# A change to a kernel

A Trainium2 kernel in raw Bass. Each change is traced through the code before it is run; then its result is given, and at the end why.

## The inputs

From the reference program:

~~~python
kernel_name = 'mk_recurrent_d1_jaxref_r4_34a3f0'
~~~

The reference program's inputs, by name, type and shape:

~~~text
L0_attn_x: float32 [4, 2048, 256]
L0_attn_Wq: float32 [256, 256]
L0_attn_bq: float32 [256]
L0_attn_Wk: float32 [256, 256]
L0_attn_bk: float32 [256]
L0_attn_Wv: float32 [256, 256]
L0_attn_bv: float32 [256]
L0_attn_gamma: float32 [1]
L0_ffn_w_gate: float32 [704, 256]
L0_ffn_w_up: float32 [704, 256]
L0_ffn_w_down: float32 [256, 704]
~~~

## The kernel

This version passes the check below. Parts that the changes do not touch are left out, as marked.

~~~python
from contextlib import ExitStack
import concourse.bass as bass
from concourse import mybir
from concourse.alu_op_type import AluOpType as ALU
ACT = mybir.ActivationFunctionType
AX = mybir.AxisListType
F32 = mybir.dt.float32
F16 = mybir.dt.float16
BF16 = mybir.dt.bfloat16
P = 128
D = 256
I = 704
BATCHES = 4
TOKENS = 2048
ROWS = BATCHES * TOKENS
PAIRS = ROWS // (2 * P)
PB = TOKENS // (2 * P)
BLK = 16
XB = D // BLK
HB = I // BLK
CH = I // 2
CB = CH // BLK
KD = D // P
NCH = 2 * I // P
LOCH = NCH // 2
GUR = 2 * I // P
R0 = (GUR + 1) // 2
RING = 12
GRING = 8
LEADA, LEADB, LEADT, LAGH, LAGE = 3, 2, 1, 2, PB
EPS_LN = 1e-5
EPS_SUM = 1e-6
TIE = 1.0 + 2.0 ** -22
BIG = 2.0 ** 22
CUT = 1.5 * BIG
XSCALE = 256.0
WTOP = 1024.0
HTOP = 256.0
MTOP = 1024.0
def build(nc, x, Wq, bq, Wk, bk, Wv, bv, gamma, w_gate, w_up, w_down, out):
    xf = x.rearrange("b c d -> (b c) d").rearrange("(u p j) d -> u p (j d)", p=P, j=2)
    of = out.rearrange("b c d -> (b c) d").rearrange("(u p j) d -> u p (j d)", p=P, j=2)
    with ExitStack() as ctx:
        def sb(name, shape, dt=F32):
            return ctx.enter_context(nc.sbuf_tensor(name, shape, dt))
        def ps(name, shape, dt=F32):
            return ctx.enter_context(nc.psum_tensor(name, shape, dt))
        def sem(name):
            return ctx.enter_context(nc.semaphore(name))
        GU = ps("GU", [P, 2, 2, 512])
        TR = ps("TR", [P, 2, 1024], F16)
        DS = ps("DS", [P, 512])
        G = ps("G", [P, 512])
# ... lines 54 to 92 left out
        xs2 = sb("xs2", [P, 2, 2 * XB], F16)
        xt = sb("xt", [P, 2 * D])
        xT = sb("xT", [P, 2 * D])
        xg = sb("xg", [P, 2 * D], F16)
# ... lines 97 to 148 left out
        DN = I + 64
        dn = [[wn[:, 2 * GUR * D + (2 * q + n) * DN:2 * GUR * D + (2 * q + n + 1) * DN] for n in range(2)]
              for q in range(2)]
        names = """consts ones gram_w w_in0 w_in1 w_in2 small_w x_in0 x_in1 stats aggr var_e rstd nb_d xs_done xhi xlo xamax xss_d xrr_d
        xs1_d xs2_d xt_d xT_d xw_d xg_d xhiq xloq x_tr x_ev gu_d sil_d h_d ham_d hss_d hrr_d hmx_d hbe_d
        hsp_d hs1_d hs2_d hun_d ht_d hT_d hw_d hg_d hhiq hloq hA_tr hB_tr hA_ev hB_ev down_d g_d s_d y_d o_d
# ... lines 155 to 158 left out
        S = {n: sem(n) for n in names}
        def wait(eng, name, value):
            if not (isinstance(value, int) and value <= 0):
                eng.wait_ge(S[name], value)
        def wait_apart(eng, name, value):
            eng.wait_ge(S["consts"], 1)
            wait(eng, name, value)
        def ring(t, u, n):
            if isinstance(u, int):
                return t[:, u % n]
            k = t[:, bass.ds(u % n, 1)]
            dims = "b c" if len(t.shape) == 4 else "b c d"
            return k.rearrange(f"p a {dims} -> p (a b) {dims[2:]}")
        def rows(t, u):
            if isinstance(u, int):
                return t[u]
            return t[bass.ds(u.with_bounds(min_val=0, max_val=PAIRS - 1), 1)].rearrange("o p n -> p (o n)")
        def blocks_first(ap, rows_, blks):
            return ap.rearrange("p (r b k) -> p r k b", r=rows_, b=blks, k=BLK)
        def places_first(ap, rows_, blks):
            return ap.rearrange("p (r k b) -> p r k b", r=rows_, b=blks, k=BLK)
        def spread(ap, rows_, blks):
            return ap.rearrange("p (r o b) -> p r o b", r=rows_, o=1).broadcast_to([P, rows_, BLK, blks])
        STEPS = {(0, 0, 0): "sums", (0, 0, 1): "gram0", (0, 1, 0): "gram1", (0, 1, 1): "cols",
                 (1, 0, 0): "turn", (1, 0, 1): "t1q", (1, 1, 0): "t1k", (1, 1, 1): "raw",
                 (2, 0, 0): "norms", (2, 0, 1): "weigh", (2, 1, 0): "tailor", (2, 1, 1): "product",
                 (3, 0, 0): "high_low", (3, 0, 1): "row"}
        def own_value(eng, value, low, high):
            r = eng.alloc_register()
            eng.reg_add(r, value, 0)
            return eng.snap(r, min_val=low, max_val=high)
        def drive(eng, iteration):
            for p in range(-LEADT, PB + 4):
                iteration(p, p % 2, 0, p - PB + 3)
            with eng.Fori(1, BATCHES - 1) as b:
                for i in range(4, PB + 4):
                    iteration(b * PB + i, i % 2, b, i - PB + 3)
            for p in range(3 * PB + 4, PAIRS + 2):
                iteration(p, p % 2, BATCHES - 1, p - 4 * PB + 3)
            with eng.Fori(PAIRS + 2, PAIRS + PB, 2) as p:
                iteration(p, 0, tail=True)
                iteration(p + 1, 1, tail=True)
            iteration(PAIRS + PB, 0, tail=True)
        def active(p, tail):
            if isinstance(p, int):
                has = lambda u: 0 <= u < PAIRS
                return dict(xa=has(p + LEADA), xb=has(p + LEADB), xt=has(p + LEADT), m=has(p), mb=has(p - 1),
                            h=has(p - LAGH), e=has(p - LAGE), o=has(p - LAGE - 1))
            on = dict.fromkeys(("xa", "xb", "xt", "m", "mb", "h"), not tail)
            return on | dict(e=True, o=True)
        def s_bank(j, m_on):
            return G[:, 0:D] if m_on else GU[:, j, 0, 0:D]
        def w_units():
            out_ = []
            for r0, r1 in ((0, R0), (R0, GUR)):
                src = blocks_first(wraw[:, r0 * D:r1 * D], r1 - r0, XB)
                out_.append((src, [places_first(gun[q][:, r0 * D:r1 * D], r1 - r0, XB) for q in range(2)], r1 - r0, XB))
            off = [0, 64]
            both = [wn[:, 2 * GUR * D + 2 * q * DN:2 * GUR * D + 2 * (q + 1) * DN]
                    .rearrange("p (n i) -> p n i", n=2)[:, :, off[q]:off[q] + I] for q in range(2)]
            src = draw.rearrange("p (r b k) -> p r k b", r=4, b=CB, k=BLK)
            out_.append((src, both, 4, CB))
            return out_
        def down_groups():
            total = NCH + LOCH + 1
            return [(n, c0, min(8, total - c0)) for n in range(2) for c0 in range(0, total, 8)]
        def down_columns(n, c):
            if c < 6:
                return dn[0][n][:, c * P:(c + 1) * P]
            if c < NCH:
                return dn[0][n][:, c * P - I:(c + 1) * P - I]
            return dn[1][n][:, (c - NCH) * P:(c - NCH + 1) * P]
        block = ctx.enter_context(nc.Block())
        @block.sync
        def _(sp):
            wr = wraw.rearrange("p (r d) -> p r d", d=D)
            def load_x(u, k):
                wait(sp, "xs_done", u - 1)
                sp.dma_start(xin[:, k].rearrange("p j d -> p (j d)"), rows(xf, u)).then_inc(S[f"x_in{k}"], 16)
            load_x(0, 0)
            sp.dma_start(wr[:, 0:5, :], w_gate[0:640].rearrange("(r p) d -> p r d", p=P)).then_inc(S["w_in0"], 16)
            sp.dma_start(wr[0:64, 5, :], w_gate[640:704]).then_inc(S["w_in0"], 16)
            sp.dma_start(wr[64:128, 5, :], w_up[0:64]).then_inc(S["w_in0"], 16)
            sp.dma_start(wr[:, 6:11, :], w_up[64:704].rearrange("(r p) d -> p r d", p=P)).then_inc(S["w_in1"], 16)
            load_x(1, 1)
            sp.dma_start(draw.rearrange("p (n i) -> p n i", n=2),
                         w_down.rearrange("(n p) i -> p n i", p=P)).then_inc(S["w_in2"], 16)
            sp.dma_start(wqkv[:, 0], Wq.rearrange("(k p) d -> p k d", p=P)).then_inc(S["small_w"], 16)
            sp.dma_start(wqkv[:, 1], Wk.rearrange("(k p) d -> p k d", p=P)).then_inc(S["small_w"], 16)
            sp.dma_start(wvx[:, :, 0:D], Wv.rearrange("(k p) d -> p k d", p=P)).then_inc(S["small_w"], 16)
            sp.dma_start(brow[:, 0], bq.rearrange("(o d) -> o d", o=1)).then_inc(S["small_w"], 16)
            sp.dma_start(brow[:, 1], bk.rearrange("(o d) -> o d", o=1)).then_inc(S["small_w"], 16)
            sp.dma_start(bbc[:, 0], bq.rearrange("(o d) -> o d", o=1).broadcast_to([P, D])).then_inc(S["small_w"], 16)
            sp.dma_start(bbc[:, 1], bk.rearrange("(o d) -> o d", o=1).broadcast_to([P, D])).then_inc(S["small_w"], 16)
            sp.dma_start(gam[:, :], gamma.rearrange("(o d) -> o d", o=1).broadcast_to([P, 1])).then_inc(S["small_w"], 16)
            for k in range(KD):
                sp.dma_start(bcol[:, k:k + 1], bq[k * P:(k + 1) * P].rearrange("(p o) -> p o", o=1)).then_inc(S["small_w"], 16)
                sp.dma_start(bcol[:, 2 + k:3 + k], bk[k * P:(k + 1) * P].rearrange("(p o) -> p o", o=1)).then_inc(S["small_w"], 16)
                sp.dma_start(wvx[:, k, D:D + 1], bv[k * P:(k + 1) * P].rearrange("(p o) -> p o", o=1)).then_inc(S["small_w"], 16)
            load_x(2, 0)
            def iteration(p, k, b=0, i=-1, tail=False):
                on = active(p, tail)
                ahead = p + LEADA + 1
                if (on["xa"] if not isinstance(p, int) else (0 <= p + LEADA and ahead < PAIRS)):
                    load_x(ahead, (k + LEADA + 1) % 2)
                if on["e"]:
                    sp.dma_start(xe[:, k], rows(xf, p - LAGE)).then_inc(S[f"xe_in{k}"], 16)
                if on["o"]:
                    e = p - LAGE - 1
                    wait(sp, "o_d", e + 1)
                    sp.dma_start(rows(of, e), o[:, 1 - k]).then_inc(S[f"out_d{1 - k}"], 16)
            drive(sp, iteration)
            sp.wait_ge(S["out_d0"], 8 * PAIRS)
            sp.wait_ge(S["out_d1"], 8 * PAIRS)
        @block.gpsimd
        def _(pool):
            g = nc.gpsimd
            g.memset(id16[:, :], 0.0).then_inc(S["consts"], 1)
            g.memset(id32[:, :], 0.0).then_inc(S["consts"], 1)
            g.memset(half[:, :], -0.5).then_inc(S["consts"], 1)
            pool.wait_ge(S["consts"], 3)
            g.affine_select(out=id16[:, :], in_=id16[:, :], compare_op=ALU.not_equal, fill=1.0, base=0,
                            pattern=[[-1, P]], channel_multiplier=1).then_inc(S["consts"], 1)
            g.affine_select(out=id32[:, :], in_=id32[:, :], compare_op=ALU.not_equal, fill=1.0, base=0,
                            pattern=[[-1, P]], channel_multiplier=1).then_inc(S["consts"], 1)
            pool.wait_ge(S["ones"], 1)
            def w_divide(z):
                src, _, r, blks = w_units()[z]
                pool.wait_ge(S["wrrd"], z + 1)
                if z == 2:
                    pool.wait_ge(S["wgd"], 1)
                g.tensor_tensor(places_first(w_t[z][:, 0:r * blks * BLK], r, blks), src,
                                spread(wrr[:, 96 * z:96 * z + r * blks], r, blks), ALU.mult).then_inc(S["wtd"], 1)
            def x_rstd(p):
                u = p + LEADA
                wait(pool, "var_e", u + 1)
                wait(pool, "xs_done", u)
                g.tensor_tensor(rs[:, :], ve[:, :], half[:, 0:2], ALU.pow).then_inc(S["rstd"], 1)
            def x_quantised_low(p, k):
                u, q = p + LEADB, (k + LEADB) % 2
                wait(pool, "xg_d", u + 1)
                wait(pool, "xs2_d", u + 1)
                wait(pool, "x_tr", 2 * (u - 1))
                g.tensor_tensor(xq[:, q, :, 0].rearrange("p j (k b) -> p j k b", b=XB),
                                xg[:, :].rearrange("p (j k b) -> p j k b", j=2, b=XB),
                                spread(xs2[:, q], 2, XB), ALU.mult).then_inc(S["xloq"], 1)
            def x_low(p, k):
                u, q = p + LEADA, (k + LEADA) % 2
                wait(pool, "xhi", u + 1)
                slot = ring(xnat, u, RING)
                g.tensor_tensor(slot[:, :, D:2 * D], xs[:, q], slot[:, :, 0:D], ALU.subtract).then_inc(S["xlo"], 1)
            def x_divide(p, k, b, first):
                u, q = p + LEADA, (k + LEADA) % 2
                if first:
                    if not (isinstance(p, int) and p < 0):
                        wait(pool, "sum_mm", b + 1)
                    one = ones32[:, 0:1].rearrange("p (a b) -> p a b", a=1).broadcast_to([P, 2, D])
                    g.tensor_tensor(xacc[:, :, :], xs[:, q], one, ALU.mult).then_inc(S["xacc_d"], 1)
                else:
                    wait(pool, "xacc_d", u)
                    g.tensor_tensor(xacc[:, :, :], xacc[:, :, :], xs[:, q], ALU.add).then_inc(S["xacc_d"], 1)
                wait(pool, "xrr_d", u + 1)
                wait(pool, "xg_d", u)
                g.tensor_tensor(xt[:, :].rearrange("p (j k b) -> p j k b", j=2, b=XB),
                                xs[:, q].rearrange("p j (b k) -> p j k b", b=XB),
                                spread(xrr[:, :], 2, XB), ALU.mult).then_inc(S["xt_d"], 1)
            x_rstd(-3)
            w_divide(0)
            x_low(-3, 1)
            w_divide(1)
            pool.wait_ge(S["wmaxd"], 2)
            g.partition_all_reduce(wall[:, :], wmax[:, :], P, bass.bass_isa.ReduceOp.max).then_inc(S["walld"], 1)
            x_divide(-3, 1, 0, True)
            x_rstd(-2)
            w_divide(2)
            x_quantised_low(-2, 0)
            x_low(-2, 0)
            x_divide(-2, 0, 0, False)
            def iteration(p, k, b=0, i=-1, tail=False):
                on = active(p, tail)
                if i == 3:
                    wait(pool, "gram_d", 2 * b + 2)
                if on["mb"]:
                    u, q = p - 1, (k + 1) % 2
                    wait(pool, "hrr_d", u + 1)
                    wait(pool, "hg_d", u)
                    g.tensor_tensor(ht[:, 0:2 * I].rearrange("p (r k b) -> p r k b", r=4, b=CB),
                                    h[:, q].rearrange("p (r k b) -> p r k b", r=4, b=CB),
                                    spread(hrr[:, q], 4, CB), ALU.mult).then_inc(S["ht_d"], 1)
                if on["xa"]:
                    x_rstd(p)
                if i == 2:
                    wait(pool, "nrm2", b + 1)
                    g.tensor_tensor(inv[:, :], nrm[:, :], half[:, :], ALU.pow).then_inc(S["inv_d"], 1)
                if on["xb"]:
                    x_quantised_low(p, k)
                if on["o"]:
                    e = p - LAGE - 1
                    wait(pool, "y_d", 2 * e + 2)
                    wait(pool, f"xe_in{1 - k}", 8 * (e - (1 - k)) + 16)
                    wait(pool, f"out_d{1 - k}", 8 * (e - (1 - k)))
                    g.tensor_tensor(o[:, 1 - k], y[:, 1 - k], xe[:, 1 - k], ALU.add).then_inc(S["o_d"], 1)
                if on["xa"]:
                    x_low(p, k)
                if i == 1:
                    for z, (t1, wT) in enumerate(((t1q, wqT), (t1k, wkT))):
                        wait(pool, "t1_ev", 2 * b + z + 1)
                        g.tensor_tensor(prod[:, z], t1[:, :, :], wT[:, :, :], ALU.mult).then_inc(S["prod1"], 1)
                        wait(pool, "prod1", 2 * b + z + 1)
                        g.tensor_tensor(prod[:, z, 0], prod[:, z, 0], prod[:, z, 1], ALU.add).then_inc(S["prod_d"], 1)
                if on["mb"]:
                    u, q = p - 1, (k + 1) % 2
                    wait(pool, "hg_d", u + 1)
                    wait(pool, "hs2_d", u + 1)
                    wait(pool, "hB_tr", 2 * (u - 1))
                    for j in range(2):
                        last = g.tensor_tensor(
                            hq[:, q, j, 0:I].rearrange("p (r k b) -> p r k b", r=2, b=CB),
                            hg[:, j * I:(j + 1) * I].rearrange("p (r k b) -> p r k b", r=2, b=CB),
                            spread(hs2[:, q, j * HB:(j + 1) * HB], 2, CB), ALU.mult)
                    last.then_inc(S["hloq"], 1)
                if on["xa"]:
                    x_divide(p, k, b, i % PB == 0)
                if i == 2:
                    wait_apart(pool, "mtop_d", b + 1)
                    g.partition_all_reduce(mall[:, :], mtop[:, :], P, bass.bass_isa.ReduceOp.max).then_inc(S["mall_d"], 1)
            drive(pool, iteration)
        @block.scalar
        def _(act):
            a = nc.scalar
            def w_abs(z):
                _, _, r, blks = w_units()[z]
                act.wait_ge(S["wtd"], z + 1)
                if z == 2:
                    act.wait_ge(S["wgd"], 1)
                a.activation(w_T[z][:, 0:r * blks * BLK], w_t[z][:, 0:r * blks * BLK], ACT.Abs, scale=BIG).then_inc(S["wTd"], 1)
            def blocks_of(r):
                b0, b1 = 8 * r, 8 * r + 8
                while b0 < b1:
                    e = min(b1, (b0 // CB + 1) * CB)
                    yield b0 // CB, b0 % CB, e - b0, b0 - 8 * r
                    b0 = e
            def gate_up_out(r):
                wview = wgu[:, :, :, :, :].rearrange("p q k m (j b) -> p (q k) m b j", b=CB)
                act.wait_ge(S["w_tr"], r + 1)
                tv = TR[:, r % 2, 0:512].rearrange("p (c b j) -> p c b j", c=4, b=8)
                for m, b0, nb, t0 in blocks_of(r):
                    last = a.copy(wview[:, :, m, b0:b0 + nb, :], tv[:, :, t0:t0 + nb, :])
                last.then_inc(S["w_ev"], 1)
            def attention_weights_out():
                for i, dst in enumerate((wqT, wkT)):
                    act.wait_ge(S["a_tr"], i + 1)
                    a.copy(dst[:, :, :], G[:, :].rearrange("p (k n) -> p k n", k=KD)).then_inc(S["a_ev"], 1)
                act.wait_ge(S["wvs_mm"], 1)
                a.copy(wvs[:, :], G[:, 0:D + 2]).then_inc(S["wvs_ev"], 1)
            def silu(p, j, c):
                n = 4 * p + 2 * j + c
                wait(act, "gu_d", n + 1)
                wait(act, "h_d", n - 1)
                if isinstance(n, int) and n == 0:
                    act.wait_ge(S["wkapd"], 1)
                a.activation(sil[:, c], GU[:, c, 0, 0:CH], ACT.Silu, scale=wkap[:, 0:1]).then_inc(S["sil_d"], 1)
            def hidden_out(p, j):
                n = 2 * (p - LAGH) + j
                wait(act, "down_d", n - 1)
                wait(act, "hA_tr", n + 1)
                a.copy(hqT[:, j, 0:6], TR[:, j, 0:6 * P].rearrange("p (c m) -> p c m", m=P)).then_inc(S["hA_ev"], 1)
                wait(act, "hB_tr", n + 1)
                a.copy(hqT[:, j, 6:NCH], TR[:, 1 - j, 0:5 * P].rearrange("p (c m) -> p c m", m=P)).then_inc(S["hB_ev"], 1)
            def rows_out(p, k, j, e_on):
                u, q = p + LEADT, (k + LEADT) % 2
                wait(act, "x_tr", 2 * u + j + 1)
                wait(act, "gu_d", 4 * (u - 1))
                if e_on:
                    wait(act, "s_d", 2 * (p - LAGE))
                a.copy(xqT[:, q, j], TR[:, j, 0:512].rearrange("p (c m) -> p c m", m=P))
                a.copy(ring(xnT, u, RING)[:, j], TR[:, j, 512:1024].rearrange("p (c m) -> p c m", m=P)).then_inc(S["x_ev"], 1)
            def g_out(p, k, j, e_on):
                u = p - LAGH
                wait(act, "down_d", 2 * u + j + 1)
                if e_on:
                    wait(act, "y_d", 2 * (p - LAGE))
                a.activation(ring(gring, u, GRING)[:, j], DS[:, 0:D], ACT.Silu,
                             scale=hun[:, (k - LAGH) % 2, j:j + 1]).then_inc(S["g_d"], 1)
            def x_abs(p, k):
                u = p + LEADB
                wait(act, "xt_d", u + 1)
                wait(act, "xg_d", u)
                a.activation(xT[:, :], xt[:, :], ACT.Abs, scale=BIG).then_inc(S["xT_d"], 1)
            def h_abs(p):
                wait(act, "ht_d", p)
                wait(act, "hg_d", p - 1)
                a.activation(hT[:, 0:2 * I], ht[:, 0:2 * I], ACT.Abs, scale=BIG).then_inc(S["hT_d"], 1)
            def x_norm(p, k):
                u, q = p + LEADA, (k + LEADA) % 2
                wait(act, "nb_d", u + 1)
                wait(act, "xlo", u - 1)
                wait(act, "xt_d", u - 1)
                for j in range(2):
                    last = a.activation(xs[:, q, j], xin[:, q, j], ACT.Identity, bias=x_shift[:, j:j + 1], scale=rs[:, j:j + 1])
                last.then_inc(S["xs_done"], 1)
                if isinstance(p, int) and p == 0:
                    act.wait_ge(S["w_tr"], GUR + len(down_groups()))
                wait(act, "xs_done", u + 1)
                a.copy(ring(xnat, u, RING)[:, :, 0:D], xs[:, q]).then_inc(S["xhi"], 1)
            x_norm(-3, 1)
            w_abs(0)
            w_abs(1)
            x_abs(-2, 0)
            attention_weights_out()
            x_norm(-2, 0)
            for r in range(R0):
                gate_up_out(r)
            w_abs(2)
            for r in range(R0, GUR):
                gate_up_out(r)
            for i, (n, c0, nc_) in enumerate(down_groups()):
                act.wait_ge(S["w_tr"], GUR + i + 1)
                a.copy(wdT[:, c0:c0 + nc_, n * P:(n + 1) * P],
                       TR[:, (GUR + i) % 2, 0:nc_ * P].rearrange("p (c m) -> p c m", m=P)).then_inc(S["w_ev"], 1)
            def iteration(p, k, b=0, i=-1, tail=False):
                on = active(p, tail)
                if i == 3:
                    wait(act, "gram_d", 2 * b + 2)
                for j in range(2):
                    if on["m"]:
                        silu(p, j, 0)
                    if on["h"]:
                        hidden_out(p, j)
                    if on["xb"] and j == 0:
                        x_abs(p, k)
                    if on["m"]:
                        silu(p, j, 1)
                    if on["xt"]:
                        rows_out(p, k, j, on["e"])
                    if on["mb"] and j == 0:
                        h_abs(p)
                    if on["h"]:
                        g_out(p, k, j, on["e"])
                    if on["xa"] and j == 0:
                        x_norm(p, k)
            drive(act, iteration)
        @block.vector
        def _(dve):
            v = nc.vector
            v.memset(ones32[:, :], 1.0).then_inc(S["ones"], 1)
            v.memset(lift[:, :], 0.0).then_inc(S["bpre"], 1)
            v.memset(Rx[:, :], 0.0).then_inc(S["bpre"], 1)
            v.memset(wvx[:, :, D + 1:D + 2], 1.0).then_inc(S["bpre"], 1)
            for n in range(2):
                v.memset(dn[1][n][:, 0:64], 0.0).then_inc(S["dupd"], 1)
            dve.wait_ge(S["bpre"], 3)
            v.memset(lift[0:1, :], XSCALE).then_inc(S["bpre"], 1)
            v.memset(lift[32:33, :], XSCALE).then_inc(S["bpre"], 1)
            def x_front(p, k):
                u, q = p + LEADA, (k + LEADA) % 2
                dve.wait_ge(S[f"x_in{q}"], 8 * (u - q) + 16)
                for j in range(2):
                    v.bn_stats(st[:, j], xin[:, q, j]).then_inc(S["stats"], 1)
            def x_var(p, k):
                u = p + LEADA
                for j in range(2):
                    v.bn_aggr(mv[:, j], st[:, j]).then_inc(S["aggr"], 1)
                dve.wait_ge(S["aggr"], 2 * u + 2)
                v.tensor_scalar(ve[:, :], mv[:, :, 1], EPS_LN, 1.0 / XSCALE ** 2, ALU.add, ALU.mult).then_inc(S["var_e"], 1)
            def x_bias(p, k):
                u = p + LEADA
                wait(dve, "rstd", u + 1)
                v.scalar_tensor_tensor(x_shift[:, :], mv[:, :, 0], -1.0, rs[:, :], ALU.mult, ALU.mult).then_inc(S["nb_d"], 1)
            def x_scales(p, k):
                u, q = p + LEADA, (k + LEADA) % 2
                wait(dve, "xs_done", u + 1)
                v.tensor_reduce(xam[:, :].rearrange("p (j b) -> p j b", j=2), xs[:, q].rearrange("p j (b k) -> p j b k", b=XB),
                                AX.X, ALU.max, apply_absolute_value=True).then_inc(S["xamax"], 1)
                wait(dve, "xamax", u + 1)
                v.tensor_scalar(xss[:, q], xam[:, :], TIE / 6.0, 1e-12 * XSCALE, ALU.mult, ALU.max).then_inc(S["xss_d"], 1)
                wait(dve, "xss_d", u + 1)
                wait(dve, "xt_d", u)
                v.reciprocal(xrr[:, :], xss[:, q]).then_inc(S["xrr_d"], 1)
                v.tensor_scalar(xs1[:, q], xss[:, q], -1.0, None, ALU.mult).then_inc(S["xs1_d"], 1)
                wait(dve, "xs1_d", u + 1)
                wait(dve, "xloq", u - 1)
                v.scalar_tensor_tensor(xs2[:, q], xss[:, q], -1.0, xs1[:, q], ALU.mult, ALU.subtract).then_inc(S["xs2_d"], 1)
            def x_round(p, k, part):
                u, q = p + LEADB, (k + LEADB) % 2
                if part == 0:
                    wait(dve, "xT_d", u + 1)
                    v.scalar_tensor_tensor(xt[:, :], xT[:, :], CUT, xt[:, :], ALU.max, ALU.add).then_inc(S["xw_d"], 1)
                if part == 1:
                    wait(dve, "xw_d", u + 1)
                    wait(dve, "xloq", u)
                    v.scalar_tensor_tensor(xg[:, :], xT[:, :], CUT, xt[:, :], ALU.max, ALU.subtract).then_inc(S["xg_d"], 1)
                if part == 2:
                    wait(dve, "xg_d", u + 1)
                    wait(dve, "x_tr", 2 * (u - 1))
                    v.tensor_tensor(xq[:, q, :, 1].rearrange("p j (k b) -> p j k b", b=XB),
                                    xg[:, :].rearrange("p (j k b) -> p j k b", j=2, b=XB),
                                    spread(xs1[:, q], 2, XB), ALU.mult).then_inc(S["xhiq"], 1)
            def h_mul(p, k, j, c):
                n = 4 * p + 2 * j + c
                wait(dve, "sil_d", n + 1)
                if j == 0 and c == 0:
                    wait(dve, "ht_d", p - 1)
                v.scalar_tensor_tensor(h[:, k, (2 * j + c) * CH:(2 * j + c + 1) * CH], GU[:, c, 1, 0:CH], wkap[:, 0:1],
                                       sil[:, c], ALU.mult, ALU.mult).then_inc(S["h_d"], 1)
            def h_scales(p, k):
                u, q = p, k
                wait(dve, "h_d", 4 * u + 4)
                v.tensor_reduce(ham[:, :].rearrange("p (r b) -> p r b", r=4),
                                h[:, q].rearrange("p (r k b) -> p r b k", r=4, b=CB), AX.X, ALU.max,
                                apply_absolute_value=True).then_inc(S["ham_d"], 1)
                wait(dve, "ham_d", u + 1)
                v.tensor_scalar(hss[:, :], ham[:, :], TIE / 6.0, 1e-12, ALU.mult, ALU.max).then_inc(S["hss_d"], 1)
                wait(dve, "hss_d", u + 1)
                v.reciprocal(hrr[:, q], hss[:, :]).then_inc(S["hrr_d"], 1)
            def h_parts(p, k, part):
                u, q = p - 1, (k + 1) % 2
                if part == 0:
                    v.tensor_reduce(hmx[:, :], hss[:, :].rearrange("p (j b) -> p j b", j=2), AX.X, ALU.max).then_inc(S["hmx_d"], 1)
                    wait(dve, "hmx_d", u + 1)
                    v.reciprocal(hbe[:, :], hmx[:, :]).then_inc(S["hbe_d"], 1)
                if part == 1:
                    wait(dve, "g_d", 2 * (u - 1))
                    v.tensor_scalar(hun[:, q], hmx[:, :], wkap[:, 1:2], None, ALU.mult).then_inc(S["hun_d"], 1)
                    wait(dve, "hbe_d", u + 1)
                    v.tensor_tensor(hsp[:, :].rearrange("p (j b) -> p j b", j=2), hss[:, :].rearrange("p (j b) -> p j b", j=2),
                                    hbe[:, :].rearrange("p (j o) -> p j o", o=1).broadcast_to([P, 2, HB]), ALU.mult).then_inc(S["hsp_d"], 1)
                if part == 2:
                    wait(dve, "hsp_d", u + 1)
                    v.tensor_scalar(hs1[:, q], hsp[:, :], -HTOP, None, ALU.mult).then_inc(S["hs1_d"], 1)
                    wait(dve, "hs1_d", u + 1)
                    wait(dve, "hloq", u - 1)
                    v.scalar_tensor_tensor(hs2[:, q], hsp[:, :], -HTOP, hs1[:, q], ALU.mult, ALU.subtract).then_inc(S["hs2_d"], 1)
            def h_round(p, k, part):
                u, q = p - 1, (k + 1) % 2
                if part == 0:
                    wait(dve, "hT_d", u + 1)
                    v.scalar_tensor_tensor(ht[:, 0:2 * I], hT[:, 0:2 * I], CUT, ht[:, 0:2 * I], ALU.max, ALU.add).then_inc(S["hw_d"], 1)
                if part == 1:
                    wait(dve, "hw_d", u + 1)
                    wait(dve, "hloq", u)
                    v.scalar_tensor_tensor(hg[:, 0:2 * I], hT[:, 0:2 * I], CUT, ht[:, 0:2 * I], ALU.max, ALU.subtract).then_inc(S["hg_d"], 1)
                if part == 2:
                    wait(dve, "hg_d", u + 1)
                    wait(dve, "hB_tr", 2 * (u - 1))
                    for j in range(2):
                        last = v.tensor_tensor(
                            hq[:, q, j, I:2 * I].rearrange("p (r k b) -> p r k b", r=2, b=CB),
                            hg[:, j * I:(j + 1) * I].rearrange("p (r k b) -> p r k b", r=2, b=CB),
                            spread(hs1[:, q, j * HB:(j + 1) * HB], 2, CB), ALU.mult)
                    last.then_inc(S["hhiq"], 1)
            def e_mul(p, k, j, m_on):
                e = p - LAGE
                n = 2 * e + j
                wait(dve, "s_d", n + 1)
                wait(dve, "g_d", n + 1)
                if j == 0:
                    wait(dve, "o_d", e - 1)
                v.scalar_tensor_tensor(y[:, k, j * D:(j + 1) * D], s_bank(j, m_on), unm[:, 0:1],
                                       ring(gring, e, GRING)[:, j], ALU.mult, ALU.mult).then_inc(S["y_d"], 1)
            def answer(b, step):
                down = 1.0 / XSCALE ** 2
                if step in ("gram0", "gram1"):
                    m = int(step == "gram1")
                    wait(dve, "gram_d", 2 * b + m + 1)
                    v.tensor_scalar(HLs[:, m], G[:, D:2 * D], down, None, ALU.mult).then_inc(S["gram_e1"], 1)
# ... lines 625 to 635 left out
                if step in ("t1q", "t1k"):
                    i, t1 = (0, t1q) if step == "t1q" else (1, t1k)
                    wait(dve, "t1_mm", 2 * b + i + 1)
                    for m in range(KD):
# ... lines 640 to 661 left out
                if step == "tailor":
                    if isinstance(b, int) and b == 0:
                        dve.wait_ge(S["wvs_ev"], 1)
                    wait(dve, "cs_mm", b + 1)
# ... lines 666 to 715 left out
            def w_scales(z):
                src, _, r, blks = w_units()[z]
                own = slice(96 * z, 96 * z + r * blks)
                dve.wait_ge(S[f"w_in{z}"], 48 if z == 0 else 16)
                v.tensor_reduce(wam[:, own].rearrange("p (r b) -> p r b", r=r), src.rearrange("p r k b -> p r b k"),
                                AX.X, ALU.max, apply_absolute_value=True).then_inc(S["wamax"], 1)
                dve.wait_ge(S["wamax"], z + 1)
                v.tensor_scalar(wss[:, own], wam[:, own], TIE / 6.0, 1e-12, ALU.mult, ALU.max).then_inc(S["wssd"], 1)
                dve.wait_ge(S["wssd"], z + 1)
                v.reciprocal(wrr[:, own], wss[:, own]).then_inc(S["wrrd"], 1)
            def w_largest():
                for m, own in enumerate((slice(0, GUR * XB), slice(192, 192 + 4 * CB))):
                    v.tensor_reduce(wmax[:, m:m + 1], wam[:, own], AX.X, ALU.max).then_inc(S["wmaxd"], 1)
# ... lines 729 to 744 left out
            def w_round(z):
                _, _, r, blks = w_units()[z]
                n = r * blks * BLK
                dve.wait_ge(S["wTd"], z + 1)
                v.scalar_tensor_tensor(w_t[z][:, 0:n], w_T[z][:, 0:n], CUT, w_t[z][:, 0:n], ALU.max, ALU.add).then_inc(S["wwd"], 1)
                dve.wait_ge(S["wwd"], z + 1)
                if z == 2:
                    dve.wait_ge(S["wlod"], 1)
                v.scalar_tensor_tensor(w_g[z][:, 0:n], w_T[z][:, 0:n], CUT, w_t[z][:, 0:n], ALU.max, ALU.subtract).then_inc(S["wgd"], 1)
            def w_scaled(z):
                _, dst, r, blks = w_units()[z]
                dve.wait_ge(S["wgd"], z + 1)
                dve.wait_ge(S["ws2d"], z + 1)
                for part, scales, done in ((0, ws1, "whid"), (1, ws2, "wlod")):
                    v.tensor_tensor(dst[part], places_first(w_g[z][:, 0:r * blks * BLK], r, blks),
                                    spread(scales[:, 96 * z:96 * z + r * blks], r, blks), ALU.mult).then_inc(S[done], 1)
            x_front(-3, 1)
            dve.wait_ge(S["stats"], 2)
            x_var(-3, 1)
            w_scales(0)
            x_bias(-3, 1)
            w_scales(1)
            x_scales(-3, 1)
            w_scales(2)
            w_largest()
            x_front(-2, 0)
            dve.wait_ge(S["stats"], 4)
            x_var(-2, 0)
            w_round(0)
            w_round(1)
            w_parts()
            w_scaled(0)
            w_scaled(1)
            for part in range(3):
                x_round(-2, 0, part)
            x_bias(-2, 0)
            dve.wait_ge(S["small_w"], 16 * (8 + 3 * KD))
            v.tensor_scalar(bcolc[:, :], bcol[:, :], float(TOKENS), None, ALU.mult).then_inc(S["bpre"], 1)
            v.tensor_scalar(cbq[:, :], brow[:, 0], float(TOKENS), None, ALU.mult).then_inc(S["bpre"], 1)
            w_round(2)
            w_scaled(2)
            dve.wait_ge(S["whid"], 3)
            for n in range(2):
                v.tensor_copy(dn[0][n][:, I:DN], dn[0][n][:, 0:64]).then_inc(S["dupd"], 1)
            x_scales(-2, 0)
            dve.wait_ge(S["bpre"], 8)
            def iteration(p, k, b=0, i=-1, tail=False):
                on = active(p, tail)
                def attention(j, c):
                    if (i, j, c) in STEPS:
                        if STEPS[(i, j, c)] == "high_low":
                            wait(dve, "y_d", 2 * (p - LAGE))
                        answer(b, STEPS[(i, j, c)])
                if on["m"]:
                    h_mul(p, k, 0, 0)
                if on["xa"]:
                    x_front(p, k)
                if on["mb"]:
                    h_parts(p, k, 0)
                if on["xa"]:
                    wait(dve, "stats", 2 * (p + LEADA) + 2)
                if on["xb"]:
                    x_round(p, k, 0)
                if on["xa"]:
                    x_var(p, k)
                if on["mb"]:
                    h_parts(p, k, 1)
                if on["xb"]:
                    x_round(p, k, 1)
                if on["mb"]:
                    h_parts(p, k, 2)
                if on["xa"]:
                    x_bias(p, k)
                attention(0, 0)
                if on["m"]:
                    h_mul(p, k, 0, 1)
                if on["xb"]:
                    x_round(p, k, 2)
                if on["mb"]:
                    h_round(p, k, 0)
                attention(0, 1)
                if on["m"]:
                    h_mul(p, k, 1, 0)
                if on["e"]:
                    e_mul(p, k, 0, on["m"])
                if on["mb"]:
                    h_round(p, k, 1)
                attention(1, 0)
                if on["xa"]:
                    x_scales(p, k)
                if on["m"]:
                    h_mul(p, k, 1, 1)
                if on["mb"]:
                    h_round(p, k, 2)
                attention(1, 1)
                if on["m"]:
                    h_scales(p, k)
                if on["e"]:
                    e_mul(p, k, 1, on["m"])
                attention(1, 2)
            drive(dve, iteration)
        @block.tensor
        def _(pe):
            t = nc.tensor
            pe.wait_ge(S["consts"], 5)
            pe.wait_ge(S["ones"], 1)
            pe.wait_ge(S["small_w"], 16 * (8 + 3 * KD))
            pe.wait_ge(S["bpre"], 3)
            for i in range(2):
                if i:
                    pe.wait_ge(S["a_ev"], i)
                for k in range(KD):
                    for n in range(KD):
                        last = t.transpose(G[:, k * D + n * P:k * D + (n + 1) * P], wqkv[:, i, n, k * P:(k + 1) * P], id32[:, :])
                last.then_inc(S["a_tr"], 1)
            pe.wait_ge(S["a_ev"], 2)
            for m in range(KD):
                last = t.matmul(G[:, 0:D + 2], ones32[:, :], wvx[:, m], start=(m == 0), stop=(m == KD - 1))
            last.then_inc(S["wvs_mm"], 1)
            for r in range(GUR):
                pe.wait_ge(S["whid"], 1 if r < R0 else 2)
                pe.wait_ge(S["wlod"], 1 if r < R0 else 2)
                if r >= 2:
                    pe.wait_ge(S["w_ev"], r - 1)
# ... lines 869 to 884 left out
            def hidden_transposes(p, k, j, c, x_on):
                u, q = p - LAGH, k
                n = 2 * u + j
                bank = (j + c) % 2
                if j == 0 and c == 0:
                    wait(pe, "hhiq", u + 1)
                    wait(pe, "hloq", u + 1)
                if (j, c) == (0, 0):
                    if isinstance(u, int) and u == 0:
                        pe.wait_ge(S["x_ev"], 2 * (LAGH + LEADT) - 1)
                    else:
                        wait(pe, "hB_ev", 2 * u)
                if (j, c) == (0, 1):
                    if isinstance(u, int) and u + LAGH + LEADT > PAIRS:
                        wait(pe, "hA_ev", 2 * u)
                    else:
                        wait(pe, "x_ev", 2 * (u + LAGH + LEADT))
                if (j, c) == (1, 0):
                    wait(pe, "hB_ev", 2 * u + 1)
                if (j, c) == (1, 1):
                    if x_on:
                        wait(pe, "x_ev", 2 * (u + LAGH + LEADT) + 1)
                    else:
                        wait(pe, "hA_ev", 2 * u + 1)
                for z in (range(6) if c == 0 else range(6, NCH)):
                    zz = z if c == 0 else z - 6
                    last = t.transpose(TR[:, bank, zz * P:(zz + 1) * P], hq[:, q, j, z * P:(z + 1) * P], id16[:, :])
                last.then_inc(S["hA_tr" if c == 0 else "hB_tr"], 1)
            def row_transposes(p, k, j, h_on):
                u, q = p + LEADT, (k + LEADT) % 2
                if j == 0:
                    wait(pe, "xhiq", u + 1)
# ... lines 917 to 927 left out
            def gate_up(p, k, j, c):
                n = 4 * p + 2 * j + c
                if j == 0 and c == 0:
                    wait(pe, "x_ev", 2 * p + 2)
                wait(pe, "h_d", n - 1)
                terms = [(0, 0), (1, 0), (1, 1)]
                for i, (a_, b_) in enumerate(terms):
                    for kc in range(KD):
                        for m in range(2):
                            last = t.matmul(GU[:, c, m, 0:CH], xqT[:, k, j, 2 * a_ + kc], wgu[:, b_, kc, 2 * m + c],
                                            start=(i == 0 and kc == 0), stop=(i == 2 and kc == KD - 1))
                last.then_inc(S["gu_d"], 1)
            def down_product(p, k, j):
                n = 2 * (p - LAGH) + j
                wait(pe, "hA_ev", n + 1)
                wait(pe, "hB_ev", n + 1)
                wait(pe, "g_d", n)
                for z in range(NCH):
                    t.matmul(DS[:, 0:D], hqT[:, j, z], wdT[:, z], start=(z == 0), stop=False)
                for z in range(LOCH + 1):
                    last = t.matmul(DS[:, 0:D], hqT[:, j, LOCH + z], wdT[:, NCH + z], start=False, stop=(z == LOCH))
                last.then_inc(S["down_d"], 1)
            def s_product(p, k, j, b, last_step, m_on):
                e = p - LAGE
                n = 2 * e + j
                bank = s_bank(j, m_on)
                if m_on or (isinstance(p, int) and p == PAIRS):
                    wait(pe, "y_d", n)
                else:
                    wait(pe, "y_d", n - 1)
                if isinstance(p, int) and p == PAIRS and j == 0:
                    pe.wait_ge(S["h_d"], 4 * PAIRS)
                if last_step:
                    wait(pe, *answered(b, last_step))
                slot = ring(xnT, e, RING)
                for i, (a_, b_) in enumerate(((1, 0), (0, 0), (0, 1))):
                    for kc in range(KD):
                        t.matmul(bank, slot[:, j, 2 * a_ + kc], Mx[:, b_, kc], start=(i == 0 and kc == 0), stop=False)
                t.matmul(bank, lift[:, :], Rx[:, :], start=False, stop=True).then_inc(S["s_d"], 1)
            def answered(b, step):
                return {"gram0": ("gram_e2", 2 * b + 1), "gram1": ("gram_e2", 2 * b + 2), "sums": ("sum_ev", b + 1),
                        "turn": ("G_ev", b + 1), "t1q": ("t1_ev", 2 * b + 1), "t1k": ("t1_ev", 2 * b + 2),
                        "cols": ("nrm1", b + 1), "norms": ("nrm2", b + 1), "weigh": ("nrm2", b + 1),
                        "raw": ("raw_ev", b + 1), "tailor": ("cs_ev", b + 1),
                        "product": ("mt_d", 4 * b + 4), "high_low": ("mats", 2 * b + 1), "row": ("mats", 2 * b + 2)}[step]
            def tile(first, n):
                return ring(xnat, first + n // 2, RING)[:, n % 2]
            def ask(b, step):
                T = TOKENS // P
                if step in ("gram0", "gram1"):
                    first = b * PB if isinstance(b, int) else own_value(pe, b * PB, PB, (BATCHES - 2) * PB)
                if step in ("gram0", "gram1"):
                    m = int(step == "gram1")
                    wait(pe, "xlo", (b + 1) * PB)
                    wait(pe, "xhi", (b + 1) * PB)
                    wait(pe, *(("gram_e2", 2 * b + 1) if m else ("sum_ev", b + 1)))
                    for n in range(T):
                        x_ = tile(first, n)
# ... lines 986 to 995 left out
                if step == "turn":
                    wait(pe, "nrm1", b + 1)
                    wait(pe, "row_ev", b + 1)
                    for k in range(KD):
                        for c in range(KD):
                            from_ = As if (k, c) == (1, 0) else HLs
                            last = t.transpose(G[:, k * D + c * P:k * D + (c + 1) * P], from_[:, c, k * P:(k + 1) * P], id32[:, :])
                    last.then_inc(S["lh_tr"], 1)
                if step in ("t1q", "t1k"):
                    wT = wqT if step == "t1q" else wkT
                    wait(pe, "G_ev", b + 1)
                    if step == "t1k":
# ... lines 1008 to 1059 left out
                if step == "row":
# ... lines 1061 to 1063 left out
                    last.then_inc(S["r_tr"], 1)
            def iteration(p, k, b=0, i=-1, tail=False):
                on = active(p, tail)
                def attention(j, c):
                    if (i, j, c) in STEPS:
                        wait(pe, "y_d", 2 * (p - LAGE) + j + c // 2)
                        ask(b, STEPS[(i, j, c)])
                for j in range(2):
                    if on["m"]:
                        gate_up(p, k, j, 0)
                    if on["h"]:
                        hidden_transposes(p, k, j, 0, on["xt"])
                        hidden_transposes(p, k, j, 1, on["xt"])
                    attention(j, 0)
                    if on["m"]:
                        gate_up(p, k, j, 1)
                    if on["xt"]:
                        row_transposes(p, k, j, on["h"])
                    attention(j, 1)
                    if on["h"]:
                        down_product(p, k, j)
                    if on["e"]:
                        s_product(p, k, j, b, STEPS.get((i, j, 1)) or STEPS.get((i, j, 0)), on["m"])
                    attention(j, 2)
            drive(pe, iteration)
_INS = ["L0_attn_x", "L0_attn_Wq", "L0_attn_bq", "L0_attn_Wk", "L0_attn_bk", "L0_attn_Wv", "L0_attn_bv",
        "L0_attn_gamma", "L0_ffn_w_gate", "L0_ffn_w_up", "L0_ffn_w_down"]
_OUT = (4, 2048, 256)
def kernel(**inputs):
# ... lines 1093 to 1097 left out
    for name in _INS:
        a = _np.ascontiguousarray(inputs[name])
        arrays[f"in_{name}"] = a
        args.append(nc.dram_tensor(f"in_{name}", a.shape, mybir.dt.from_np(a.dtype), kind="ExternalInput").ap())
    out = nc.dram_tensor("out_0", _OUT, F32, kind="ExternalOutput").ap()
    build(nc, *args, out)
    r = _run(nc, [arrays], core_ids=[0])
    return r.results[0]["out_0"]
~~~

## The check

Each version is built for the chip and then run in the instruction-level simulator with its race detector on. The run must end, and the outputs must be finite and agree with the reference within bounds. A version can fail by a data race, a semaphore race, a deadlock, NaN or inf, wrong values, a read of memory that it has not written, or a refusal by the build. The simulator fills memory that was never written with NaN and refuses most reads of bytes that still belong to an earlier tile. The race detector takes semaphore waits and drains, with what follows from them, as order. Queue order serves between TensorE's matmuls and transposes, except in the row-tile case below; on another engine it does not order a compute instruction's write after an earlier compute instruction's read, whatever the distance. It also counts as data races, when nothing orders them, two engines on one PSUM bank and 32-partition quadrant, reads included; two matmuls from different row tiles of one tiling mode into one bank and quadrant; and two Pool instructions in which different Q7 cores both read or both write the same 16 partitions, the cores being counted from each operand's start partition. A wait on an engine's compute instruction covers its earlier compute instructions. Most reads of SBUF or PSUM bytes last written under another tensor's name are refused, padding included.

## Change 1, to the kernel above

~~~diff
--- before.py
+++ after.py
@@ -202,9 +202,9 @@
         def active(p, tail):
             if isinstance(p, int):
                 has = lambda u: 0 <= u < PAIRS
-                return dict(xa=has(p + LEADA), xb=has(p + LEADB), xt=has(p + LEADT), m=has(p), mb=has(p - 1),
+                return dict(xf=has(p + LEADA + 1), xa=has(p + LEADA), xb=has(p + LEADB), xt=has(p + LEADT), m=has(p), mb=has(p - 1),
                             h=has(p - LAGH), e=has(p - LAGE), o=has(p - LAGE - 1))
-            on = dict.fromkeys(("xa", "xb", "xt", "m", "mb", "h"), not tail)
+            on = dict.fromkeys(("xf", "xa", "xb", "xt", "m", "mb", "h"), not tail)
             return on | dict(e=True, o=True)
         def s_bank(j, m_on):
             return G[:, 0:D] if m_on else GU[:, j, 0, 0:D]
@@ -258,9 +258,8 @@
             load_x(2, 0)
             def iteration(p, k, b=0, i=-1, tail=False):
                 on = active(p, tail)
-                ahead = p + LEADA + 1
-                if (on["xa"] if not isinstance(p, int) else (0 <= p + LEADA and ahead < PAIRS)):
-                    load_x(ahead, (k + LEADA + 1) % 2)
+                if on["xf"]:
+                    load_x(p + LEADA + 1, (k + LEADA + 1) % 2)
                 if on["e"]:
                     sp.dma_start(xe[:, k], rows(xf, p - LAGE)).then_inc(S[f"xe_in{k}"], 16)
                 if on["o"]:
@@ -334,6 +333,7 @@
             x_quantised_low(-2, 0)
             x_low(-2, 0)
             x_divide(-2, 0, 0, False)
+            x_rstd(-1)
             def iteration(p, k, b=0, i=-1, tail=False):
                 on = active(p, tail)
                 if i == 3:
@@ -345,8 +345,6 @@
                     g.tensor_tensor(ht[:, 0:2 * I].rearrange("p (r k b) -> p r k b", r=4, b=CB),
                                     h[:, q].rearrange("p (r k b) -> p r k b", r=4, b=CB),
                                     spread(hrr[:, q], 4, CB), ALU.mult).then_inc(S["ht_d"], 1)
-                if on["xa"]:
-                    x_rstd(p)
                 if i == 2:
                     wait(pool, "nrm2", b + 1)
                     g.tensor_tensor(inv[:, :], nrm[:, :], half[:, :], ALU.pow).then_inc(S["inv_d"], 1)
@@ -358,8 +356,6 @@
                     wait(pool, f"xe_in{1 - k}", 8 * (e - (1 - k)) + 16)
                     wait(pool, f"out_d{1 - k}", 8 * (e - (1 - k)))
                     g.tensor_tensor(o[:, 1 - k], y[:, 1 - k], xe[:, 1 - k], ALU.add).then_inc(S["o_d"], 1)
-                if on["xa"]:
-                    x_low(p, k)
                 if i == 1:
                     for z, (t1, wT) in enumerate(((t1q, wqT), (t1k, wkT))):
                         wait(pool, "t1_ev", 2 * b + z + 1)
@@ -378,7 +374,10 @@
                             spread(hs2[:, q, j * HB:(j + 1) * HB], 2, CB), ALU.mult)
                     last.then_inc(S["hloq"], 1)
                 if on["xa"]:
+                    x_low(p, k)
                     x_divide(p, k, b, i % PB == 0)
+                if on["xf"]:
+                    x_rstd(p + 1)
                 if i == 2:
                     wait_apart(pool, "mtop_d", b + 1)
                     g.partition_all_reduce(mall[:, :], mtop[:, :], P, bass.bass_isa.ReduceOp.max).then_inc(S["mall_d"], 1)
@@ -491,12 +490,12 @@
                         silu(p, j, 1)
                     if on["xt"]:
                         rows_out(p, k, j, on["e"])
+                    if on["xa"] and j == 0:
+                        x_norm(p, k)
                     if on["mb"] and j == 0:
                         h_abs(p)
                     if on["h"]:
                         g_out(p, k, j, on["e"])
-                    if on["xa"] and j == 0:
-                        x_norm(p, k)
             drive(act, iteration)
         @block.vector
         def _(dve):
@@ -787,6 +786,9 @@
             for n in range(2):
                 v.tensor_copy(dn[0][n][:, I:DN], dn[0][n][:, 0:64]).then_inc(S["dupd"], 1)
             x_scales(-2, 0)
+            x_front(-1, 1)
+            dve.wait_ge(S["stats"], 6)
+            x_var(-1, 1)
             dve.wait_ge(S["bpre"], 8)
             def iteration(p, k, b=0, i=-1, tail=False):
                 on = active(p, tail)
@@ -798,23 +800,17 @@
                 if on["m"]:
                     h_mul(p, k, 0, 0)
                 if on["xa"]:
-                    x_front(p, k)
+                    x_bias(p, k)
                 if on["mb"]:
                     h_parts(p, k, 0)
-                if on["xa"]:
-                    wait(dve, "stats", 2 * (p + LEADA) + 2)
                 if on["xb"]:
                     x_round(p, k, 0)
-                if on["xa"]:
-                    x_var(p, k)
                 if on["mb"]:
                     h_parts(p, k, 1)
                 if on["xb"]:
                     x_round(p, k, 1)
                 if on["mb"]:
                     h_parts(p, k, 2)
-                if on["xa"]:
-                    x_bias(p, k)
                 attention(0, 0)
                 if on["m"]:
                     h_mul(p, k, 0, 1)
@@ -823,17 +819,22 @@
                 if on["mb"]:
                     h_round(p, k, 0)
                 attention(0, 1)
+                if on["e"]:
+                    e_mul(p, k, 0, on["m"])
                 if on["m"]:
                     h_mul(p, k, 1, 0)
-                if on["e"]:
-                    e_mul(p, k, 0, on["m"])
                 if on["mb"]:
                     h_round(p, k, 1)
                 attention(1, 0)
                 if on["xa"]:
                     x_scales(p, k)
+                if on["xf"]:
+                    x_front(p + 1, 1 - k)
+                    wait(dve, "stats", 2 * (p + LEADA + 1) + 2)
                 if on["m"]:
                     h_mul(p, k, 1, 1)
+                if on["xf"]:
+                    x_var(p + 1, 1 - k)
                 if on["mb"]:
                     h_round(p, k, 2)
                 attention(1, 1)
~~~

### Trace

**Step 1. Hunks.**
1. `active`: new key `xf`, has(p+4); in the Fori loop it follows `not tail`.
2. SP: `load_x(p+4)` is guarded by `xf`.
3. Pool prologue: adds `x_rstd(-1)` (reads ve, writes rs, increments rstd).
4. Pool loop: `x_rstd(p)` at the start becomes `x_rstd(p+1)` after `x_divide`; `x_low` moves from before the i==1 block to just before `x_divide` (xnat, xlo).
5. Act: `x_norm` moves ahead of `h_abs` and `g_out` at j=0 (xs, xnat, xs_done, xhi).
6. DVE prologue: adds `x_front(-1,1)`, a stats wait of 6 and `x_var(-1,1)`.
7. DVE loop: `x_bias(p)` follows the first `h_mul`; `x_front(p+1)`/`x_var(p+1)` follow `x_scales(p)`; `e_mul` j=0 goes ahead of `h_mul(1,0)` (G bank, y).

Constants: PB=8, PAIRS=32, LEADA=3, LAGE=8, RING=12.

**Step 2. Trip counts.** `drive` gives p=-1..11, then Fori p=12..27, then 28..33, then the tail. `xf` holds for p=-1..11 (u=3..15), 12..27 (u=16..31), and is false at 28 since has(32) is false. The prologue supplies u=0,1,2. Stats, aggr, var_e and rstd therefore each cover u=0..31 once. `xa` runs to p=28 (u=31), where `x_bias(28)` waits rstd 32, produced by Pool at p=27. The old SP guard for integers, p≥-3 and p+4<32, selects the same trips from -1 on. The counts agree.

**Step 3. Parities and load values.** `x_front(p+1, 1-k)` has q=(1-k+3)%2=k, and u=p+4 has parity k. Prologue: u=2, q=0, waits x_in0 at 8·2+16=32, the second load in slot 0. At p=-1: u=3, q=1, x_in1 at 32, from `load_x(3,1)`. At p=12: u=16, x_in0 at 144, nine loads (u=0..16 even). At p=27: u=31, x_in1 at 256, sixteen loads. Each value is the full total for that slot, so no partial DMA count can meet it.

**Step 4. Is xin overwritten while read?** `load_x(p+4)` waits xs_done p+3, so `x_norm` of u=p+2, the previous occupant, is finished. That `x_norm` waited nb_d, and `x_bias` comes after the `bn_stats` on u=p+2. Both readers are covered.

**Step 5. st and mv on the DVE.** Queue order does not protect a write after a read here. st: `x_front(p+1)` overwrites what `bn_aggr` of u=p+3 read; `dve.wait_ge(S["aggr"], 2 * u + 2)` in the earlier `x_var` closes that. The new st is read only after `wait(dve, "stats", 2 * (p + LEADA + 1) + 2)`, exactly 2u+2 for u=p+4.

mv: `x_var(p+1)` overwrites what `x_bias(p)` reads. Is there a wait between? `x_scales(p)` waits xs_done p+4, and `x_norm(p)` waited nb_d p+4. In the prologue `x_scales(-2)` waits xs_done 2, hence nb_d 2, before `x_front(-1)`. The other mv reader, the ve instruction, is covered through var_e, rstd and the rstd wait in `x_bias`. In the new place after `x_scales` the overwrite is safe.

**Step 6. ve, rs and x_shift.** ve for u=p+4 is written after `x_bias(p)` waited rstd p+4, meaning Pool has read ve of u=p+3. rs for u=p+4 is written after `wait(pool, "xs_done", u)`, so `x_norm` of u=p+3 and, through nb_d, `x_bias(p)` have read the old rs. x_shift is rewritten by `x_bias(p)` only after rstd p+4, whose Pool instruction waited xs_done p+3; the last `x_norm` has read it. First trip: `x_rstd(-1)` waits var_e 3 and xs_done 2, and `x_bias(-1)` waits rstd 3. All ordered.

**Step 7. Pool's later `x_low`.** It still precedes `x_divide`, whose first xs read has no xhi wait of its own; the `xhi` wait in `x_low` still stands before it. `x_norm(p)` waits xlo p+2 and xt_d p+2, so readers of the xs slot two trips earlier are complete; DVE's reduce comes before xrr_d, which `x_divide` waited on. PE's gram0 at p=5 wants xlo 8, given by Pool at p=4, and nothing in that Pool trip needs PE's trip 5: its hB_tr wait is 2·(3-1)=4, from PE trips 2 and 3. xnat slot 0 is reused by u=12 at p=9; Act and Pool waited gram_d 2 at p=8. No conflict.

**Step 8. Does the new loop of waits close on itself?** `x_bias(p)` needs `x_rstd(p)` at the end of Pool trip p-1. That trip needs hg_d, hs2_d, xrr_d and var_e from DVE trip p-1, and xs_done from Act trip p-1: all earlier trips. `x_norm(p)` then needs only nb_d of this trip, and DVE reaches `x_bias(p)` after `h_mul(p,0,0)`, whose silu Act issues before `x_norm`. `h_abs` later feeds `h_round` 0, after `x_bias`. No cycle.

At i==2 the all-reduce now waits behind `x_rstd(p+1)`, hence behind DVE's `x_var`. Lines of `answer` are left out, but `x_var` precedes attention(1,1). A wait for mall_d in attention(1,0) would already hang on `x_divide`, which needs `x_scales` after it. At i==1 the t1_ev values come from attention(0,1) and (1,0), which do not wait for this trip's `x_low`.

**Step 9. `x_front` against SP.** Load u=p+4 opens SP trip p. Ahead of it stands o_d p-9 from trip p-1, whose Pool add needs y_d of e=p-10. Both are older than DVE trip p. It proceeds.

**Step 10. `e_mul` j=0 before `h_mul(1,0)`.** It waits s_d 2(p-8)+1. PE reaches that `s_product` after gate_up(0,1), which needs h_d 4p, and `down_product`, which needs g_d 2(p-2) and the evacuations. None needs `h_mul(1,0)`; gate_up(1,0) comes after `s_product` on PE. `last_step` answers belong to attention(0,0) or (0,1), still ahead of `e_mul`. `s_product` is partly left out, and its printed waits agree.

Bank G: PE's next use waits y_d 2e+1, so the DVE read is finished; the attention segment around `e_mul` is unchanged. With m off (p≥32) no `h_mul` is present. The Trainium skill's PSUM page makes a same bank and quadrant overlap an error even at different columns; these waits exclude it.

**Step 11. Act order at p=0.** `x_norm(0)` waits w_tr GUR + len(groups), all issued by PE before its loop, with Act's evacuations also earlier. h_abs(0) is absent. No stall.

**Step 12. Weighing.** No operand shape or engine changed. The riskiest new access is `bn_aggr` of `x_var(p+1)` over mv while `x_bias(p)` could read it; xs_done in `x_scales(p)` closes it. Counts, slots and waits close at first, middle and last trips, so a pass is expected; the left-out lines of `answer` and `ask` are the residue of doubt.

Verdict before the run: it passes the check (chance of passing: 90 in 100).

### Result

The version passed the check.

## Why change 1 passed

A near version read memory that it had not written, or went out of bounds:

~~~text
OOBError: RegAP byte_offset=8388608 out of bounds for memref in_L0_attn_x with byte size max_offset=8388608
~~~

From that version to this one:

~~~diff
--- before.py
+++ after.py
@@ -257,7 +257,8 @@
                 sp.dma_start(wvx[:, k, D:D + 1], bv[k * P:(k + 1) * P].rearrange("(p o) -> p o", o=1)).then_inc(S["small_w"], 16)
             load_x(2, 0)
-            load_x(3, 1)
             def iteration(p, k, b=0, i=-1, tail=False):
                 on = active(p, tail)
+                if on["xf"]:
+                    load_x(p + LEADA + 1, (k + LEADA + 1) % 2)
                 if on["e"]:
                     sp.dma_start(xe[:, k], rows(xf, p - LAGE)).then_inc(S[f"xe_in{k}"], 16)
@@ -266,7 +267,4 @@
                     wait(sp, "o_d", e + 1)
                     sp.dma_start(rows(of, e), o[:, 1 - k]).then_inc(S[f"out_d{1 - k}"], 16)
-                ahead = p + LEADA + 2
-                if on["xf"] and not (isinstance(p, int) and ahead >= PAIRS):
-                    load_x(ahead, (k + LEADA) % 2)
             drive(sp, iteration)
             sp.wait_ge(S["out_d0"], 8 * PAIRS)
~~~

The easiest break is the runtime loop. There `p` is not an integer, so `active` returns `xf` as `not tail`, which is true on every trip of the batch loop, and no per-trip bound check stands there. What keeps the load legal is the distance. `with eng.Fori(1, BATCHES - 1) as b` gives b=1 and 2, with i=4..11, so p=12..27, and `load_x(p + LEADA + 1, ...)` reaches at most row block 31 of `PAIRS`=32.

The near version loaded `ahead = p + LEADA + 2`. Its test `isinstance(p, int) and ahead >= PAIRS` cannot act on a register, so at p=27 it asked for block 32. One block is 2·128·256·4 = 262144 bytes, and 32 of them make 8388608, exactly the `byte_offset` in the message and exactly the size of `in_L0_attn_x`. `with_bounds(min_val=0, max_val=PAIRS - 1)` did not bring the address back inside. The rule comes from the code's counts and the message.

The earlier statistics are also ordered: `x_var(p + 1, 1 - k)` overwrites `mv` only after `x_scales(p, k)` has waited `xs_done`, which follows `nb_d` and so the `x_bias` that read it.

The trace in hindsight. The forecast was right. Step 2 decided the part the near version got wrong: p=12..27 gives u=16..31, so no load passes block 31. Steps 5 and 6 carry the rest, the reuse of `mv`, `ve`, `rs` and `x_shift`. One remark in step 10 is false: it calls `s_product` partly left out, but that function is printed whole; its waits are as the step says, so the step's conclusion stands. Step 8 rested on left-out lines of `answer` for the all-reduce and the `t1_ev` order; the pass settles that for the simulator, while a chip was not run. Step 12 named `mv` as riskiest and did not single out the load bound.

To carry over. When a prefetch distance changes in a loop with both integer and register trips, compute the largest index of the register loop by hand: a guard under `isinstance(p, int)` does nothing there, and in this case `with_bounds` did not keep the address inside the tensor.
